# A change to a kernel

A Trainium2 kernel in raw Bass. Each change is traced through the code before it is run; then its result is given, and at the end why.

## The inputs

The reference program's inputs, by name, type and shape:

~~~text
L0_attn_x: float32 [1, 4096, 256]
L0_attn_ln_w: float32 [256]
L0_attn_ln_b: float32 [256]
L0_attn_W_in: float32 [256, 768]
L0_attn_conv_w: float32 [384, 3]
L0_attn_A: float32 [16, 16]
L0_attn_Bm: float32 [16, 384]
L0_attn_Cm: float32 [384, 16]
L0_attn_W_out: float32 [384, 256]
L0_ffn_sim_matrix: float32 [256, 16]
L0_ffn_gates: float32 [16]
L0_ffn_q_proj: float32 [16, 256, 128]
L0_ffn_k_proj: float32 [16, 256, 128]
L0_ffn_v_proj: float32 [16, 256, 128]
L0_ffn_o_proj: float32 [16, 128, 256]
L0_c: float32 [1, 256]
L0_wmod: float32 [256, 1536]
~~~

## The kernel

This version passes the check below. Parts that the changes do not touch are left out, as marked.

~~~python
from contextlib import ExitStack
import concourse.bass as bass
from concourse import mybir
F32 = mybir.dt.float32
F32R = mybir.dt.float32r
ALU = mybir.AluOpType
ACT = mybir.ActivationFunctionType
AX_X = mybir.AxisListType.X
def adaln_block_kernel(nc, x, ln_w, ln_b, w_in, conv_w, a_mat, a_mat_t, bm_t, cm_t, w_out,
                       sim, gates, q_proj, k_proj, v_proj, o_proj, cond, wmod, out):
    P = 128
    N, C = x.shape
    KC = C // P
    INNER = w_in.shape[1] // 2
    FI = INNER // P
    S = a_mat.shape[0]
    TAPS = conv_w.shape[1]
    E, _, H = q_proj.shape
    BT = 512
    TT = BT // P
    NB = N // BT
# ... lines 22 to 25 left out
    assert NB * S == P and NB % 2 == 0 and NB >= 4 and FI == 3 and KC == 2 and TT == 4 and E == 16
    assert H == P
    GT = BT * S // P
    SCAN = BT.bit_length() - 1
    X2_COLS = TT * C
    x2_dram = nc.dram_tensor("x2_scratch", (N, C), F32).ap()
# ... lines 32 to 37 left out
    def upto(i, p, per, k=0):
        return i * (2 * per) + (p * per + k)
    def wait(eng, sem, value):
        if not isinstance(value, int) or value > 0:
            eng.wait_ge(sem, value)
# ... lines 43 to 51 left out
        def wait(self):
            self.eng.wait_ge(self.sem, self.base + self.n)
# ... lines 54 to 64 left out
    with ExitStack() as whole:
# ... lines 66 to 75 left out
        modv = sb("modv", [P, 6, C])
# ... lines 77 to 79 left out
        ps = whole.enter_context(nc.psum_tensor("ps", [P, 8, 512], F32))
        memory = sb("memory", [P, 11 * C * TT + 768])
# ... lines 82 to 99 left out
        xt = carve([TT, C])
        hb = carve([TT, C])
        sg = carve([FI, BT])
        n2 = carve([TT, C], at=2 * X2_COLS)
        ht = carve([KC, BT], at=3 * X2_COLS)
        h2 = carve([TT, C])
        x2 = carve([TT, C])
        gy = carve([FI, BT])
        h2t = carve([KC, BT])
        wmod_at = taken[0]
        data = carve([FI, BT + TAPS - 1])
        cv = carve([FI, BT])
        wmod_ld = carve([KC, 6 * C], at=wmod_at)
# ... lines 113 to 117 left out
        w_third = carve([KC, 3, H], at=6 * X2_COLS + FI * BT)
# ... lines 119 to 136 left out
        powers = sb("powers", [P, SCAN, pad + P])
# ... lines 138 to 143 left out
        col_inv = sb("col_inv", [P, E])
        half_e = sb("half_e", [P, E])
        wout = sb("wout", [P, FI, C])
# ... lines 147 to 152 left out
        cw = sb("cw", [P, FI, TAPS])
        bmt = sb("bmt", [P, FI, S])
# ... lines 155 to 191 left out
        w_lo_ready = sem("w_lo_ready")
# ... lines 193 to 199 left out
        col_inv_ready = sem("col_inv_ready")
# ... lines 201 to 205 left out
        col_ss = sem("col_ss")
# ... lines 207 to 217 left out
        proj_evac = sem("proj_evac")
# ... lines 219 to 225 left out
        bu_ready = sem("bu_ready")
# ... lines 227 to 231 left out
        scan_add = sem("scan_add")
# ... lines 233 to 239 left out
        out_mm = sem("out_mm")
# ... lines 241 to 248 left out
        h2t_ready = sem("h2t_ready")
# ... lines 250 to 270 left out
        MOE_BANKS, QK_BANK = 4, 7
# ... lines 272 to 277 left out
        SCAN_AT = {1 + 2 * k: k for k in range(SCAN)}
# ... lines 279 to 290 left out
        with nc.Block() as block:
            @block.sync
            def _(sp):
# ... lines 294 to 309 left out
                for dst, src in params:
                    sp.dma_start(dst, src).then_inc(params_in, 16)
                sp.wait_ge(zeroed, 1)
                for g in range(NB):
                    rows = slice(S * g, S * g + S)
                    sp.dma_start(powers[rows, 0, pad + S * g:pad + S * g + S], a_mat_t).then_inc(a_in, 16)
                    sp.dma_start(powers_t[rows, 0, S * g:S * g + S], a_mat).then_inc(a_in, 16)
                def load_w(e0, e1):
                    for e in range(e0, e1):
                        if e >= W_BUFS:
                            sp.wait_ge(w_lo_ready, e - W_BUFS + 1)
                        for t, proj in enumerate((q_proj, k_proj, v_proj)):
                            sp.dma_start(w_staged[e % W_BUFS][:, :, t], proj[e].rearrange("(k p) h -> p k h", p=P)
                                         ).then_inc(w_in_sem[e % W_BUFS], 16)
# ... lines 324 to 345 left out
                load_w(0, 6)
                x_load(0, 1)
                load_w(6, 9)
# ... lines 349 to 357 stand in the diff
                        x_load(i + 1, p)
                    if ahead >= 1:
                        states_round(*following(i, p))
# ... lines 361 to 363 left out
                    if ahead == 0:
                        for g in range(NB - 1):
                            if g == 0:
                                sp.wait_ge(h2t_ready, NB)
# ... lines 368 to 388 left out
            def _(pool):
# ... lines 390 to 392 left out
                nc.gpsimd.memset(half_e[:], -0.5)
                nc.gpsimd.memset(eps[:], 1e-5)
                nc.gpsimd.memset(ones_f[:], 1.0).then_inc(pool_const, 1)
                pool.wait_ge(pool_const, 1)
                nc.gpsimd.affine_select(out=ident[:], in_=ones_f[:], compare_op=ALU.is_equal, fill=0.0, base=0,
                                        pattern=[[1, P]], channel_multiplier=-1).then_inc(pool_const, 1)
# ... lines 399 to 406 stand in the diff
                    link_a.done(nc.gpsimd.tensor_tensor(var_eps[:, n], mv[:, n, :, 1], eps[:], ALU.add))
                    link_a.wait()
                    nc.gpsimd.tensor_tensor(rs[:, n], var_eps[:, n], minus_half[:], ALU.pow).then_inc(rs_ready, 1)
                def first_norms(i, p):
                    link_a.block(i, p)
                    inv_std(i, p, 0)
                    inv_std(i, p, 1)
                def low_hidden(i, p):
                    pool.wait_ge(ht_ready, upto(i, p, 1, 1))
                    nc.gpsimd.tensor_tensor(xt_lo[1 - p], ht, xt_hi[1 - p].bitcast(F32), ALU.subtract
                                            ).then_inc(ht_lo_ready, 1)
                def second_norm(i, p):
                    link_b.block(i, p)
                    pool.wait_ge(mv2_ready, upto(i, p, 1, 1))
                    link_b.done(nc.gpsimd.tensor_tensor(var_eps[:, 2], mv[:, 2, :, 1], eps[:], ALU.add))
                    link_b.wait()
                    nc.gpsimd.tensor_tensor(rs[:, 2], var_eps[:, 2], minus_half[:], ALU.pow).then_inc(rs2_ready, 1)
                def residual(i, p):
                    pool.wait_ge(n2_ready, upto(i, p, 1, 1))
                    ga = modv[:, 2:3, :].to_broadcast([P, TT, C])
                    nc.gpsimd.tensor_tensor(hb, hb, ga, ALU.mult).then_inc(h_scaled, 1)
                    wait(pool, x2_out, upto(i, p, 16, 0))
                    wait(pool, h2_ready, upto(i, p, 1, 0))
                    pool.wait_ge(h_scaled, upto(i, p, 1, 1))
                    nc.gpsimd.tensor_tensor(x2, xt, hb, ALU.add).then_inc(r_ready, 1)
                def conv_out(i, p):
                    pool.wait_ge(csig_ready, upto(i, p, 1, 1))
                    nc.gpsimd.tensor_tensor(sg, sg, cv, ALU.mult).then_inc(u_ready, 1)
                def row_norms(i, p):
                    pool.wait_ge(sumsq_ready, upto(i, p, 1, 1))
                    wait(pool, w_ready, upto(i, p, 1, 0))
                    apart(pool)
                    link_b.done(nc.gpsimd.tensor_scalar(sumsq[:], sumsq[:], 1e-24, None, ALU.max))
                    link_b.wait()
                    nc.gpsimd.tensor_tensor(inv_norm[:], sumsq[:], minus_half[:], ALU.pow
                                            ).then_inc(inv_norm_ready, 1)
                    pool.wait_ge(h2t_ready, upto(i, p, 1, 1))
# ... lines 444 to 449 stand in the diff
                def pieces(ahead, c, a):
                    if ahead >= 2:
                        first_norms(*a)
                        low_hidden(*a)
                    second_norm(*c)
                    row_norms(*c)
# ... lines 456 to 462 stand in the diff
                slots(pool, slot)
            @block.scalar
            def _(act):
# ... lines 466 to 474 left out
                nc.scalar.copy(modv[:, 3], ps[:, X1, C:2 * C])
                nc.scalar.copy(modv[:, 2], ps[:, X1, 0:C]).then_inc(mod_copied, 1)
                def split_w(e0, e1):
                    for e in range(e0, e1):
                        act.wait_ge(w_in_sem[e % W_BUFS], 16 * 3 * (e // W_BUFS + 1))
                        nc.scalar.copy(w_hi[:, :, e], w_staged[e % W_BUFS]).then_inc(w_hi_ready, 1)
                def hidden(i, p):
                    act.wait_ge(n2_transposed, upto(i, p, 1, 1))
                    wait(act, moe_mm, upto(i, p, STEPS, -2 * STEPS))
                    for k in range(KC):
                        nc.scalar.activation(ht[:, k], ps[:, X1 + k, :], ACT.Identity,
                                             bias=lnb[:, k:k + 1], scale=lnw[:, k:k + 1])
# ... lines 487 to 493 stand in the diff
                        act.wait_ge(mod_mm, 1)
                        nc.scalar.mul(data[:, :, 0:TAPS - 1], ident[:, 0:FI * (TAPS - 1)].rearrange(
                            "p (f j) -> p f j", f=FI), 0.0)
# ... lines 497 to 511 stand in the diff
                    wait(act, bu_mm, upto(i, p, 1, 0))
                    act.wait_ge(ht_lo_ready, upto(i, p, 1, 1))
                    nc.scalar.activation(sg, cv, ACT.Sigmoid).then_inc(csig_ready, 1)
                def bu_store(i, p):
                    act.wait_ge(bu_mm, upto(i, p, 1, 1))
                    wait(act, bu_out, upto(i, p, 16, 0))
                    nc.scalar.copy(bu[:], ps[0:S, X1, :]).then_inc(bu_ready, 1)
                    act.wait_ge(bu_ready, upto(i, p, 1, 1))
                    act.dma_start(bu_dram[bass.ds(i * 2 + p, 1)].rearrange("a (g s) t -> s (a g) t", s=S),
                                  bu[:].rearrange("s (g t) -> s g t", g=NB)).then_inc(bu_out, 16)
                def row_squares(i, p):
                    act.wait_ge(h2_ready, upto(i, p, 1, 1))
                    wait(act, inv_norm_ready, upto(i, p, 1, 0))
                    wait(act, logits_mm, upto(i, p, 1, 0))
                    for t in range(TT):
                        ins = nc.scalar.activation(h2t[:, t // 2, (t % 2) * C:(t % 2 + 1) * C], h2[:, t], ACT.Square,
                                                   accum_out=sumsq[:, t:t + 1])
                    ins.then_inc(sumsq_ready, 1)
                def x_parts(i, p):
                    act.wait_ge(h2_transposed, upto(i, p, 1, 1))
                    act.wait_ge(sumsq_ready, upto(i, p, 1, 1))
                    src = ps[:, X1:X1 + 2, :]
                    nc.scalar.copy(h2t, src)
                    wait(act, moe_mm, upto(i, p, STEPS, -STEPS))
                    if not (isinstance(i, int) and 2 * i + p == NB - 1):
                        act.wait_ge(proj_mm, upto(i, p, 2 * FI, 4 * FI))
                    nc.scalar.copy(xt_hi[p], src).then_inc(h2t_ready, 1)
                def exp(i, p):
                    act.wait_ge(shifted_ready, upto(i, p, 1, 1))
                    nc.scalar.activation(shifted[:], shifted[:], ACT.Exp).then_inc(exp_ready, 1)
# ... lines 542 to 550 left out
                def last_tile(t):
                    tile, cols = NT - TT + t, slice(N - BT + t * P, N - BT + (t + 1) * P)
# ... lines 553 to 558 left out
                        ins.then_inc(k_hi_ready, 1)
                    nc.scalar.copy(qk_st[:, t % 2, 0], ps[:, QK_BANK, 0:P]).then_inc(qk_ready, 1)
                    act.wait_ge(qk_ready, tile + 1)
# ... lines 562 to 568 stand in the diff
                split_w(6, 9)
                def pieces(ahead, c, a, tile):
                    if ahead >= 2:
# ... lines 572 to 578 stand in the diff
                    if ahead >= 2:
                        conv_sigmoid(*a)
                    exp(*c)
                    if ahead >= 2:
# ... lines 583 to 593 stand in the diff
                    else:
                        act.wait_ge(q_in, 16)
                        act.wait_ge(moe_mm, (NB - 1) * STEPS)
# ... lines 597 to 612 left out
            def _(dve):
                link, more = Link(dve, dve_a, DVE_A), Link(dve, dve_b, DVE_B)
                taps = Link(dve, conv_link, TAPS - 2)
                tt, tr, ts = nc.vector.tensor_tensor, nc.vector.tensor_reduce, nc.vector.tensor_scalar
                def split_w(e0, e1):
                    for e in range(e0, e1):
                        dve.wait_ge(w_hi_ready, e + 1)
                        tt(w_lo[:, :, e], w_staged[e % W_BUFS], w_hi[:, :, e].bitcast(F32), ALU.subtract
                           ).then_inc(w_lo_ready, 1)
                def stats(src, n, chain):
                    for t in range(TT):
                        ins = nc.vector.bn_stats(bst[:, n, t], src[:, t])
# ... lines 625 to 630 left out
                def normalize(dst, src, n):
                    for t in range(TT):
                        ins = ts(dst[:, t], src[:, t], mv[:, n, t, 0:1], rs[:, n, t:t + 1], ALU.subtract, ALU.mult)
                    return ins
                def modulate(dst, src, n, first):
                    for t in range(TT):
                        ins = nc.vector.scalar_tensor_tensor(out=dst[:, t], in0=src[:, t], scalar=mv[:, n, t, 0:1],
                                                             in1=modv[:, first], op0=ALU.subtract, op1=ALU.mult)
                    return ins
                def shift(dst, n, second):
                    for t in range(TT):
                        ins = nc.vector.scalar_tensor_tensor(out=dst[:, t], in0=dst[:, t], scalar=rs[:, n, t:t + 1],
                                                             in1=modv[:, second], op0=ALU.mult, op1=ALU.add)
                    return ins
                def norm_piece(n, i, p):
# ... lines 646 to 649 left out
                    elif n == 1:
# ... lines 651 to 653 left out
                    elif n == 2:
# ... lines 655 to 657 left out
                    elif n == 3:
# ... lines 659 to 664 left out
                def conv_piece(j, i, p):
                    if j == 0:
                        taps.block(i, p)
                        dve.wait_ge(proj_evac, upto(i, p, 2 * FI, FI))
                    else:
                        taps.wait()
                    for f in range(FI):
                        ins = nc.vector.scalar_tensor_tensor(out=cv[:, f], in0=data[:, f, j:j + BT],
                                                             scalar=cw[:, f, j:j + 1], in1=cv[:, f],
                                                             op0=ALU.mult, op1=ALU.add)
                    if j < TAPS - 2:
                        taps.done(ins)
                    else:
                        ins.then_inc(conv_ready, 1)
# ... lines 679 to 683 left out
                def scan_step(k, i, p):
                    if k == 0 and isinstance(i, int) and i == 0 and p == 0:
                        dve.wait_ge(scan_in, 16)
                    dve.wait_ge(scan_mm, upto(i, p, SCAN, k + 1))
                    tt(scan_s[(k + 1) % 2][:], scan_s[k % 2][:], ps[:, X0, (k % 2) * GT:(k % 2 + 1) * GT], ALU.add
                       ).then_inc(scan_add, 1)
                def state_parts(i, p):
                    dve.wait_ge(scan_add, upto(i, p, SCAN, SCAN))
                    wait(dve, st_out, upto(i, p, 32, 0))
                    nc.vector.tensor_copy(s_parts[:, 0], scan_s[SCAN % 2][:]).then_inc(s_hi_ready, 1)
                    dve.wait_ge(s_hi_ready, upto(i, p, 1, 1))
                    tt(s_parts[:, 1], scan_s[SCAN % 2][:], s_parts[:, 0].bitcast(F32), ALU.subtract
                       ).then_inc(s_parts_ready, 1)
                def gate_times_y(i, p):
                    dve.wait_ge(y_mm, upto(i, p, 1, 1))
                    dve.wait_ge(proj_evac, upto(i, p, 2 * FI, 2 * FI))
                    tt(gy, gy, ps[:, X0:X0 + FI, :], ALU.mult).then_inc(gy_ready, 1)
                def op(ins):
                    more.done(ins)
                out_ps = ps[:, X0:X0 + 2, :].rearrange("p b (t c) -> p (b t) c", c=C)
                def x2_piece(n, i, p):
                    if n == 0:
                        more.block(i, p)
                        dve.wait_ge(out_mm, upto(i, p, 1, 1))
                        dve.wait_ge(r_ready, upto(i, p, 1, 1))
                        tt(x2, x2, out_ps, ALU.add).then_inc(x2_ready, 1)
                    elif n == 1:
# ... lines 711 to 714 left out
                    elif n == 2:
# ... lines 716 to 720 left out
                    elif n == 3:
# ... lines 722 to 731 left out
                def route_piece(n, i, p):
# ... lines 733 to 740 left out
                    elif n == 1:
# ... lines 742 to 747 left out
                    elif n == 2:
# ... lines 749 to 754 left out
                    elif n == 3:
# ... lines 756 to 759 left out
                    elif n == 4:
# ... lines 761 to 765 left out
                    elif n == 5:
# ... lines 767 to 770 left out
                    elif n == 6:
# ... lines 772 to 775 left out
                    elif n == 7:
# ... lines 777 to 782 left out
                    elif n == 8:
# ... lines 784 to 788 left out
                    elif n == 9:
# ... lines 790 to 797 left out
                def piece(n, kind, c, a, ahead):
                    if kind == "norm" and ahead >= 2:
                        norm_piece(n, *a)
                    elif kind == "conv" and ahead >= 2:
                        conv_piece(n, *a)
                    elif kind == "carry":
                        carry_in(*c)
                    elif kind == "gate":
                        gate_times_y(*c)
                    elif kind == "x2":
                        x2_piece(n, *c)
                    elif kind == "route":
# ... lines 810 to 814 left out
                def pow_copy(k):
                    dve.wait_ge(pow_mm, k)
                    nc.vector.tensor_copy(powers[:, k, pad:], ps[:, QK_BANK, 0:P])
                    nc.vector.tensor_copy(powers_t[:, k % 2], ps[:, QK_BANK, P:2 * P]).then_inc(pow_ready, 1)
# ... lines 819 to 834 left out
                ts(modv[:, 1], ps[:, X0, C:2 * C], 1.0, None, ALU.add)
                nc.vector.tensor_copy(modv[:, 0], ps[:, X0, 0:C])
                nc.vector.tensor_copy(modv[:, 5], ps[:, X2, C:2 * C])
                pre.done(ts(modv[:, 4], ps[:, X2, 0:C], 1.0, None, ALU.add))
# ... lines 839 to 841 left out
                ts(col_inv[:], ps[:, QK_BANK, 0:E], 1e-24, None, ALU.max).then_inc(col_ss, 1)
                norm_piece(2, 0, 0)
                pow_copy(1)
                norm_piece(3, 0, 0)
                pow_copy(2)
# ... lines 847 to 853 stand in the diff
                dve.wait_ge(mod_copied, 1)
                for n, g in enumerate((2, 5)):
                    ins = ts(g_tmp[:, n], modv[:, g], 0.0, 2.0, ALU.is_ge, ALU.mult)
# ... lines 857 to 865 left out
                    ins = nc.vector.scalar_tensor_tensor(out=modv[:, g], in0=modv[:, g], scalar=0.25,
                                                         in1=g_tmp[:, n], op0=ALU.max, op1=ALU.mult)
                ins.then_inc(mod_ready, 1)
# ... lines 869 to 876 stand in the diff
                third = slice(2 * S, 3 * S)
                tt(cm_parts[third, :], cm_ld[third, :], cm_parts[third, :].bitcast(F32), ALU.subtract
                   ).then_inc(parts_ready, 1)
                dve.wait_ge(mod_ready, 1)
                tt(wout[:], wout[:], modv[:, 2:3, :].to_broadcast([P, FI, C]), ALU.mult).then_inc(wout_ready, 1)
                dve.wait_ge(col_inv_ready, 1)
# ... lines 883 to 906 stand in the diff
                    for s in range(STEPS):
                        t, e = divmod(s, E)
                        dve.wait_ge(moe_mm, upto(i, p, STEPS, s + 1))
                        src, w, dst = ps[:, s % MOE_BANKS, 0:H3], w_cur[:, p, t, e:e + 1], acc[:, t % 2]
                        if e == 0:
# ... lines 912 to 916 left out
                            ts(dst, src, w, None, ALU.mult).then_inc(moe_acc, 1)
                        else:
                            dve.wait_ge(moe_acc, upto(i, p, STEPS, s))
                            nc.vector.scalar_tensor_tensor(out=dst, in0=src, scalar=w, in1=dst,
                                                           op0=ALU.mult, op1=ALU.add).then_inc(moe_acc, 1)
                        if ahead:
# ... lines 923 to 925 left out
                            if s in SCAN_AT:
                                scan_step(SCAN_AT[s], *c)
                                if SCAN_AT[s] == SCAN - 1:
# ... lines 929 to 931 left out
                        elif s >= MAX_FROM and (s - MAX_FROM) % 2 == 1 and (s - MAX_FROM) // 2 < MAX_EARLY:
# ... lines 933 to 935 left out
            def _(pe):
# ... lines 937 to 948 left out
                def next_power(k):
                    pe.wait_ge(pow_ready, k)
                    m, mt = powers[:, k - 1, pad:], powers_t[:, (k - 1) % 2]
                    nc.tensor.matmul(ps[:, QK_BANK, 0:P], mt, m, start=True, stop=True)
                    nc.tensor.matmul(ps[:, QK_BANK, P:2 * P], m, mt, start=True, stop=True).then_inc(pow_mm, 1)
                def n2_transposes(i, p):
                    pe.wait_ge(n2_ready, upto(i, p, 1, 1))
                    for k in range(KC):
                        for t in range(TT):
# ... lines 958 to 966 stand in the diff
                    for k in range(KC):
                        for n, (a, b) in enumerate(((win_hi, xt_hi), (win_hi, xt_lo), (win_lo, xt_hi))):
# ... lines 969 to 978 stand in the diff
                    ins.then_inc(bu_mm, 1)
                def carry_piece(i, p):
                    pe.wait_ge(w_ready, upto(i, p, 1, 0))
                    pe.wait_ge(s_parts_ready, upto(i, p, 1, 0))
                    nc.tensor.matmul(ps[0:S, X0, P:P + 1], powers[:, 0, pad + P - S:pad + P],
                                     scan_s[SCAN % 2][:, GT - 1:GT], start=True, stop=True).then_inc(carry_mm, 1)
                def scan_piece(k, i, p, first=False):
                    d = 1 << k
                    if k:
                        pe.wait_ge(scan_add, upto(i, p, SCAN, k))
                    elif first:
# ... lines 990 to 992 left out
                    src, dst = scan_s[k % 2], ps[:, X0, (k % 2) * GT:(k % 2 + 1) * GT]
                    if d < GT:
                        nc.tensor.matmul(dst[:, d:GT], pw_m(k), src[:, 0:GT - d], start=True, stop=True)
                        ins = nc.tensor.matmul(dst[:, 0:d], pw_m(k, 1), src[:, GT - d:GT], start=True, stop=True)
                    else:
                        ins = nc.tensor.matmul(dst, pw_m(k, d // GT), src[:], start=True, stop=True)
                    ins.then_inc(scan_mm, 1)
                def y_piece(i, p, ahead):
                    pe.wait_ge(st_in, upto(i, p, 48, 48))
                    pe.wait_ge(bu_ready, upto(i, p, 1, 1))
                    if ahead >= 2:
                        pe.wait_ge(ht_ready, upto(i, p, 1, 2))
                    for f in range(FI):
# ... lines 1006 to 1008 left out
                def out_piece(i, p):
                    pe.wait_ge(gy_ready, upto(i, p, 1, 1))
                    for t in range(TT):
                        dst = ps[:, X0 + t // 2, (t % 2) * C:(t % 2 + 1) * C]
                        for f in range(FI):
                            ins = nc.tensor.matmul(dst, gy[:, f, t * P:(t + 1) * P], wout[:, f, :],
                                                   start=(f == 0), stop=(f == FI - 1))
                    ins.then_inc(out_mm, 1)
                def h2_transposes(i, p):
                    pe.wait_ge(h2_ready, upto(i, p, 1, 1))
                    if not (isinstance(i, int) and 2 * i + p == NB - 1):
                        pe.wait_ge(proj_evac, upto(i, p, 2 * FI, 4 * FI))
# ... lines 1021 to 1025 left out
                def logits_piece(i, p):
                    pe.wait_ge(h2t_ready, upto(i, p, 1, 1))
# ... lines 1028 to 1045 left out
                                     start=True, stop=True).then_inc(max_mm, 1)
                pe.wait_ge(col_ss, 1)
                for k in range(1, 3):
# ... lines 1049 to 1077 stand in the diff
                    pe.wait_ge(xlo_ready, upto(i, p, 1, 1))
                    for s in range(STEPS):
                        t, e = divmod(s, E)
                        wait(pe, moe_acc, upto(i, p, STEPS, s - MOE_BANKS + 1))
                        rows = slice(t * P, (t + 1) * P)
                        for k in range(KC):
                            for n, (x_part, w_part) in enumerate(((xt_hi, w_hi), (xt_hi, w_lo), (xt_lo, w_hi))):
                                ins = nc.tensor.matmul(
                                    ps[:, s % MOE_BANKS, 0:H3], x_part[p][:, k, rows],
# ... lines 1087 to 1093 stand in the diff
                                carry_piece(*c)
                            if s in SCAN_AT:
                                scan_piece(SCAN_AT[s], *c)
# ... lines 1097 to 1104 left out
                        if ahead >= 2:
                            if s == PE_TRANSPOSE_N2:
                                n2_transposes(*a)
                            if PE_PROJECT <= s < PE_PROJECT + 2 * FI:
                                project(s - PE_PROJECT, *a)
                            if s == PE_BU:
                                input_term(*a)
# ... lines 1112 to 1121 left out
        o_hi = sb("o_hi", [P, E, C], F32R)
        o_lo = sb("o_lo", [P, E, C], F32R)
        o_stage = k_t.rearrange("p (e c) -> p e c", e=E)
        PB = 3
# ... lines 1126 to 1133 left out
        w_out_s = sb("w_out_s", [P, 2, TT, E])
        y = carve([2, C], at=2 * N + 4 * BT)
        yo = carve([2, C], at=2 * N + 4 * BT + 2 * C)
        x2b = sb("x2b", [P, TT, C])
# ... lines 1138 to 1159 left out
        y_acc = sem("y_acc")
# ... lines 1161 to 1163 left out
        tail_scaled = sem("tail_scaled")
        tail_summed = sem("tail_summed")
        tail_acc = sem("tail_acc")
        tail_joined = sem("tail_joined")
        out_done = [sem("out_done0"), sem("out_done1")]
        S_BANK, MAX_BANK, O_BANK, Y_BANK, NEG_BANK = 0, 2, 3, 5, 7
        MAX_BANKS = (MAX_BANK, NEG_BANK)
        SUM_BANK = Y_BANK
# ... lines 1172 to 1175 left out
        MAX_DONE = max(j for j in range(NT) if MAX_AT[j]) + 1
        O_FROM = 2 * NB
        LAG = 2
# ... lines 1179 to 1184 stand in the diff
        def n_act(j):
            return sum(by_act(m) for m in range(j))
        def n_dve(j):
            return j - n_act(j)
# ... lines 1189 to 1203 left out
        with nc.Block() as block:
# ... lines 1205 to 1223 left out
            def _(pool):
                def finish_tile(i, p, t):
                    pool.wait_ge(y_acc, upto(i, p, TT * E, (t + 1) * E))
# ... lines 1227 to 1232 left out
                def body(i, p, first, last):
                    for j in range(NT):
# ... lines 1235 to 1243 left out
                        if not first and j % PAIRS == LAG + 1 and j >= PAIRS:
                            finish_tile(*before(i, p), j // PAIRS - 1)
                    if not first:
                        finish_tile(*before(i, p), TT - 1)
                def finish():
                    done = 0
                    for j in range(NT):
                        if not by_act(j):
                            continue
                        t, a = j // PAIRS, n_act(j)
                        halves = [pf[:, a % PB, n * C:(n + 1) * C] for n in range(2)]
                        total = act_part[:, t % 2]
                        pool.wait_ge(tail_scaled, a + 1)
# ... lines 1257 to 1267 left out
            def _(act):
# ... lines 1269 to 1289 left out
                def body(i, p, first, last):
                    more = not last and not (isinstance(i, int) and i == NB // 2 - 1)
                    for j in range(NT):
                        if more and j == PB:
                            load_q(i + 1, p)
                        if first and j % 2 == 1 and j // 2 < NB - 2:
                            split_v(j // 2 + 2)
                        if first and j == O_FROM:
                            act.wait_ge(o_in, 16)
                        if first and O_FROM <= j < O_FROM + E // 2:
                            pair = slice(2 * (j - O_FROM), 2 * (j - O_FROM) + 2)
# ... lines 1301 to 1317 left out
                def finish():
# ... lines 1319 to 1321 left out
                    for j in range(NT):
                        if not by_act(j):
                            continue
                        t, a = j // PAIRS, n_act(j)
                        act.wait_ge(o_mm, (NB - 1) * NT + j + 1)
                        if a >= PB:
                            before_it = a - PB + 1
                            act.wait_ge(tail_summed, 2 * before_it - (before_it + len(ACT_PAIRS) - 1) // len(ACT_PAIRS))
# ... lines 1330 to 1336 stand in the diff
            def _(dve):
                def split_q(i, p):
                    dve.wait_ge(q_hi_ready, upto(i, p, 1, 1))
                    nc.vector.tensor_tensor(q_lo[:, p], q_st[:, p], q_hi[:, p].bitcast(F32), ALU.subtract
                                            ).then_inc(q_lo_ready, 1)
                def low_k(g):
                    dve.wait_ge(k_hi_ready, g + 1)
                    keys = slice(g * BT, (g + 1) * BT)
                    nc.vector.tensor_tensor(k_lo[:, keys], k_t[:, keys], k_hi[:, keys].bitcast(F32), ALU.subtract
                                            ).then_inc(k_lo_ready, 1)
                def low_v(g):
                    dve.wait_ge(v_hi_ready, g + 1)
                    keys = slice(g * TT, (g + 1) * TT)
                    nc.vector.tensor_tensor(v_lo[:, keys], v_all[:, keys], v_hi[:, keys].bitcast(F32), ALU.subtract
                                            ).then_inc(v_lo_ready, 1)
                def low_o(n):
                    dve.wait_ge(o_hi_ready, n + 1)
                    pair = slice(2 * n, 2 * n + 2)
# ... lines 1355 to 1379 left out
                def accumulate(i, p, j):
                    t, pair = divmod(j, PAIRS)
                    dve.wait_ge(o_mm, upto(i, p, NT, j + 1))
                    for n in range(2):
                        e = 2 * pair + n
                        src, w = ps[:, Y_BANK + j % 2, n * C:(n + 1) * C], w_out_s[:, p, t, e:e + 1]
                        if e == 0:
                            wait(dve, yo_ready, upto(i, p, TT, t - 1))
                            nc.vector.tensor_scalar(y[:, t % 2], src, w, None, ALU.mult).then_inc(y_acc, 1)
                        else:
                            dve.wait_ge(y_acc, upto(i, p, TT * E, t * E + e))
                            nc.vector.scalar_tensor_tensor(out=y[:, t % 2], in0=src, scalar=w, in1=y[:, t % 2],
                                                           op0=ALU.mult, op1=ALU.add).then_inc(y_acc, 1)
# ... lines 1393 to 1396 left out
                def softmax_sums(i, p):
# ... lines 1398 to 1400 left out
                    nc.vector.tensor_tensor(w_out_s[:, p], w_all[:, tiles(i, p, 0, TT), :],
                                            inv_sum[:].to_broadcast([P, TT, E]), ALU.mult).then_inc(w_out_ready, 1)
                    dve.wait_ge(w_out_ready, upto(i, p, 1, 1))
                def body(i, p, first, last):
                    for j in range(NT + LAG):
                        if first and j // 2 < NB - 1:
                            (low_v if j % 2 else low_k)(j // 2 + 1)
                        if first and O_FROM < j <= O_FROM + E // 2:
# ... lines 1409 to 1418 left out
                        if not first:
# ... lines 1420 to 1425 left out
                def finish():
# ... lines 1427 to 1430 left out
                    def join(t, chain):
                        dve.wait_ge(tail_summed, (t + 1) * ADDS)
                        dve.wait_ge(tail_acc, chain)
# ... lines 1434 to 1442 left out
                    for j in range(NT):
                        if by_act(j):
                            continue
                        t, pair = divmod(j, PAIRS)
# ... lines 1447 to 1453 stand in the diff
                                else:
                                    dve.wait_ge(yo_scaled, NT - TT + t - 1)
                                nc.vector.tensor_scalar(y[:, t % 2], src, w, None, ALU.mult).then_inc(tail_acc, 1)
                            else:
                                dve.wait_ge(tail_acc, chain)
                                nc.vector.scalar_tensor_tensor(out=y[:, t % 2], in0=src, scalar=w, in1=y[:, t % 2],
                                                               op0=ALU.mult, op1=ALU.add).then_inc(tail_acc, 1)
# ... lines 1461 to 1466 left out
            def _(pe):
# ... lines 1468 to 1480 left out
                def scores(i, p, j):
# ... lines 1482 to 1485 left out
                    keys, dst = slice(j * P, (j + 1) * P), ps[:, S_BANK + j % 2, :]
                    nc.tensor.matmul(dst, k_hi[:, keys], q_hi[:, p], start=True, stop=False)
                    nc.tensor.matmul(dst, k_hi[:, keys], q_lo[:, p], start=False, stop=False)
                    nc.tensor.matmul(dst, k_lo[:, keys], q_hi[:, p], start=False, stop=False)
                    nc.tensor.matmul(dst, ones_r[:], neg_row[:, p], start=False, stop=True).then_inc(s_mm, 1)
                def values(i, p, j):
# ... lines 1492 to 1494 left out
                    dst, buf = ps[:, O_BANK + p, :], j % PB
                    nc.tensor.matmul(dst, v_hi[:, j], p_hi[:, buf], start=(j == 0), stop=False)
                    nc.tensor.matmul(dst, v_lo[:, j], p_hi[:, buf], start=False, stop=False)
                    nc.tensor.matmul(dst, v_hi[:, j], p_lo[:, buf], start=False, stop=(j == NT - 1)).then_inc(pv_mm, 1)
                def sums(i, p):
                    pe.wait_ge(p_summed, upto(i, p, NT, NT))
                    wait(pe, y_acc, upto(i, p, TT * E, 0))
# ... lines 1502 to 1505 left out
                def project(i, p, j, tail=False):
                    t, pair = divmod(j, PAIRS)
                    if j == 0:
# ... lines 1509 to 1520 stand in the diff
                                               start=(n == 0), stop=(n == 2))
                    ins.then_inc(o_mm, 1)
                def start():
# ... lines 1524 to 1528 left out
                def body(i, p, first, last):
                    for j in range(NT + LAG):
                        if first and j % TT == 0 and j < NT:
                            pe.wait_ge(k_lo_ready, j // TT + 1)
                        if first and j % TT == LAG:
# ... lines 1534 to 1541 left out
                        if not first and j == 1:
                            sums(*before(i, p))
                        if not first and j >= LAG:
                            project(*before(i, p), j - LAG)
                        if j >= LAG:
                            values(i, p, j - LAG)
                    if first:
                        pe.wait_ge(o_lo_ready, E // 2)
                def finish():
                    sums(NB // 2 - 1, 1)
                    for j in range(NT):
                        project(NB // 2 - 1, 1, j, tail=True)
# ... lines 1554 to 1578 left out
~~~

## The check

Each version is built for the chip and then run in the instruction-level simulator with its race detector on. The run must end, and the outputs must be finite and agree with the reference within bounds. A version can fail by a data race, a semaphore race, a deadlock, NaN or inf, wrong values, a read of memory that it has not written, or a refusal by the build. The simulator fills memory that was never written with NaN and refuses most reads of bytes that still belong to an earlier tile.

## Change 1, to the kernel above

~~~diff
--- before.py
+++ after.py
@@ -349,9 +349,8 @@
                 scan_load(0, 0)
                 load_w(9, 12)
                 states_round(0, 0)
-                load_w(12, 15)
+                load_w(12, E)
                 x2_store(0, 0)
-                load_w(15, E)
                 scan_load(0, 1)
                 def slot(i, p, ahead):
                     if ahead >= 2:
@@ -399,8 +398,6 @@
                 for e in range(E):
                     ins = nc.gpsimd.memset(rank[:, :, e], float(E - e))
                 ins.then_inc(pool_const, 1)
-                pool.wait_ge(col_ss, 1)
-                nc.gpsimd.tensor_tensor(col_inv[:], col_inv[:], half_e[:], ALU.pow).then_inc(col_inv_ready, 1)
                 link_a, link_b = Link(pool, pool_a, POOL_A), Link(pool, pool_b, POOL_B)
                 def inv_std(i, p, n):
                     pool.wait_ge(mv_ready, upto(i, p, 2, n + 1))
@@ -444,6 +441,8 @@
                     nc.gpsimd.tensor_tensor(xt_lo[p], h2t, xt_hi[p].bitcast(F32), ALU.subtract
                                             ).then_inc(xlo_ready, 1)
                 first_norms(0, 0)
+                pool.wait_ge(col_ss, 1)
+                nc.gpsimd.tensor_tensor(col_inv[:], col_inv[:], half_e[:], ALU.pow).then_inc(col_inv_ready, 1)
                 pool.wait_ge(win_free, 1)
                 pool.wait_ge(mod_ready, 1)
                 residual(0, 0)
@@ -456,7 +455,12 @@
                     if ahead >= 2:
                         conv_out(*a)
                         residual(*a)
-                pieces(2, (0, 0), (0, 1))
+                first_norms(0, 1)
+                low_hidden(0, 1)
+                conv_out(0, 1)
+                second_norm(0, 0)
+                row_norms(0, 0)
+                residual(0, 1)
                 def slot(i, p, ahead):
                     if ahead:
                         pieces(ahead, following(i, p), (i + 1, p))
@@ -487,7 +491,7 @@
                         ins = nc.scalar.activation(xt_hi[1 - p][:, k], ps[:, X1 + k, :], ACT.Identity,
                                                    bias=lnb[:, k:k + 1], scale=lnw[:, k:k + 1])
                     ins.then_inc(ht_ready, 1)
-                def project_out(i, p, first=False):
+                def data_out(i, p, first=False):
                     wait(act, conv_ready, upto(i, p, 1, 0))
                     wait(act, u_ready, upto(i, p, 1, 0))
                     if first:
@@ -497,15 +501,18 @@
                     else:
                         nc.scalar.copy(data[:, :, 0:TAPS - 1], data[:, :, BT:BT + TAPS - 1]).then_inc(halo_ready, 1)
                         act.wait_ge(halo_ready, upto(i, p, 1, 0))
-                    for f in range(2 * FI):
+                    evacuate_projection(0, FI, i, p)
+                def gates_out(i, p):
+                    wait(act, out_mm, upto(i, p, 1, 0))
+                    evacuate_projection(FI, 2 * FI, i, p)
+                def evacuate_projection(f0, f1, i, p):
+                    for f in range(f0, f1):
                         act.wait_ge(proj_mm, upto(i, p, 2 * FI, f + 1))
                         src = ps[:, X0 + (f + 2) % 3, :]
                         if f < FI:
                             nc.scalar.copy(data[:, f, TAPS - 1:], src)
                             nc.scalar.mul(cv[:, f], src, cw[:, f, TAPS - 1:TAPS]).then_inc(proj_evac, 1)
                         else:
-                            if f == FI:
-                                wait(act, out_mm, upto(i, p, 1, 0))
                             nc.scalar.activation(gy[:, f - FI], src, ACT.Sigmoid).then_inc(proj_evac, 1)
                 def conv_sigmoid(i, p):
                     act.wait_ge(conv_ready, upto(i, p, 1, 1))
@@ -562,7 +569,8 @@
                     act.dma_start(qk_dram[:, 0, cols], qk_st[:, t % 2, 0]).then_inc(qk_out[t % 2], 16)
                 split_w(0, 3)
                 hidden(0, 0)
-                project_out(0, 0, first=True)
+                data_out(0, 0, first=True)
+                gates_out(0, 0)
                 conv_sigmoid(0, 0)
                 split_w(3, 6)
                 bu_store(0, 0)
@@ -572,7 +580,8 @@
                         hidden(*a)
                     tile(0)
                     if ahead >= 2:
-                        project_out(*a)
+                        data_out(*a)
+                        gates_out(*a)
                     tile(1)
                     row_squares(*c)
                     x_parts(*c)
@@ -583,11 +592,18 @@
                         bu_store(*a)
                     tile(2)
                     tile(3)
-                def more_weights(t):
-                    split_w(9 + 3 * t, min(12 + 3 * t, E))
-                    if t == 1:
-                        act.wait_ge(w_lo_ready, 15)
-                pieces(2, (0, 0), (0, 1), more_weights)
+                hidden(0, 1)
+                split_w(9, 12)
+                data_out(0, 1)
+                conv_sigmoid(0, 1)
+                split_w(12, 15)
+                gates_out(0, 1)
+                bu_store(0, 1)
+                split_w(15, E)
+                act.wait_ge(w_lo_ready, 15)
+                row_squares(0, 0)
+                x_parts(0, 0)
+                exp(0, 0)
                 def slot(i, p, ahead):
                     if ahead:
                         pieces(ahead, following(i, p), (i + 1, p), lambda t: evacuate(i, p, t))
@@ -847,7 +863,7 @@
                 dve.wait_ge(win_hi_ready, 1)
                 tt(win_lo, win, win_hi.bitcast(F32), ALU.subtract).then_inc(win_free, 1)
                 norm_piece(4, 0, 0)
-                for k in range(3, 6):
+                for k in range(3, 5):
                     pow_copy(k)
                 dve.wait_ge(ht_ready, 1)
                 tt(xt_lo[1], ht, xt_hi[1].bitcast(F32), ALU.subtract).then_inc(ht_lo_ready, 1)
@@ -869,8 +885,7 @@
                 split_w(0, 3)
                 for n in range(TAPS - 1):
                     conv_piece(n, 0, 0)
-                for k in range(6, SCAN):
-                    pow_copy(k)
+                pow_copy(5)
                 dve.wait_ge(csig_ready, 1)
                 tt(sg, sg, cv, ALU.mult).then_inc(u_ready, 1)
                 dve.wait_ge(cm_hi_ready, 1)
@@ -883,24 +898,26 @@
                 for k in range(KC):
                     ins = tt(sn[:, k], simt[:, k], col_inv[:], ALU.mult)
                 ins.then_inc(sn_ready, 1)
+                for k in range(6, SCAN):
+                    pow_copy(k)
                 for n in range(NORM_PIECES):
                     norm_piece(n, 0, 1)
-                    if n == 0:
+                    if n == 3:
                         split_w(3, 6)
                 split_w(6, 9)
                 for k in range(SCAN):
                     scan_step(k, 0, 0)
                 state_parts(0, 0)
+                for n in range(TAPS - 1):
+                    conv_piece(n, 0, 1)
                 split_w(9, 12)
                 gate_times_y(0, 0)
+                split_w(12, 15)
                 for n in range(X2_PIECES):
                     x2_piece(n, 0, 0)
-                for n in range(TAPS - 1):
-                    conv_piece(n, 0, 1)
-                split_w(12, 15)
+                split_w(15, E)
                 for n in range(ROUTE_PIECES):
                     route_piece(n, 0, 0)
-                split_w(15, E)
                 def slot(i, p, ahead):
                     c, a = following(i, p), (i + 1, p)
                     dve.wait_ge(w_ready, upto(i, p, 1, 1))
@@ -958,9 +975,12 @@
                             ins = nc.tensor.transpose(ps[:, X1 + k, t * P:(t + 1) * P],
                                                       n2[:, t, k * P:(k + 1) * P], ident[:])
                     ins.then_inc(n2_transposed, 1)
-                def project(f, i, p):
+                def project(f, i, p, early=False):
                     if f == 0:
                         pe.wait_ge(ht_lo_ready, upto(i, p, 1, 1))
+                        if early:
+                            pe.wait_ge(scan_add, upto(i, p, SCAN, 0))
+                    if f == (FI if early else 0):
                         wait(pe, x2_ready, upto(i, p, 1, 0))
                     wait(pe, proj_evac, upto(i, p, 2 * FI, f - 2))
                     cols = slice(f * P, (f + 1) * P)
@@ -969,10 +989,11 @@
                             ins = nc.tensor.matmul(ps[:, X0 + (f + 2) % 3, :], a[:, k, cols], b[1 - p][:, k, :],
                                                    start=(k == 0 and n == 0), stop=(k == KC - 1 and n == 2))
                     ins.then_inc(proj_mm, 1)
-                def input_term(i, p):
+                def input_term(i, p, first=False):
                     pe.wait_ge(u_ready, upto(i, p, 1, 1))
                     pe.wait_ge(proj_evac, upto(i, p, 2 * FI, 2 * FI))
-                    wait(pe, h2t_ready, upto(i, p, 1, 0))
+                    if not first:
+                        wait(pe, h2t_ready, upto(i, p, 1, 0))
                     for f in range(FI):
                         ins = nc.tensor.matmul(ps[0:S, X1, :], bmt[:, f, :], sg[:, f, :],
                                                start=(f == 0), stop=(f == FI - 1))
@@ -1049,29 +1070,34 @@
                     next_power(k)
                 pe.wait_ge(mod_copied, 1)
                 n2_transposes(0, 0)
-                for k in range(3, 6):
+                for k in range(3, 5):
                     next_power(k)
                 pe.wait_ge(win_free, 1)
                 for f in range(2 * FI):
                     project(f, 0, 0)
+                next_power(5)
+                input_term(0, 0)
                 for k in range(6, SCAN):
                     next_power(k)
-                input_term(0, 0)
                 pe.wait_ge(bu_ready, 1)
                 n2_transposes(0, 1)
                 pe.wait_ge(pow_ready, SCAN)
                 for k in range(SCAN):
                     scan_piece(k, 0, 0, first=True)
+                for f in range(FI):
+                    project(f, 0, 1, early=True)
                 pe.wait_ge(parts_ready, 1)
                 pe.wait_ge(wout_ready, 1)
+                pe.wait_ge(proj_evac, 3 * FI)
                 y_piece(0, 0, 2)
                 out_piece(0, 0)
-                for f in range(2 * FI):
-                    project(f, 0, 1)
+                for f in range(FI, 2 * FI):
+                    project(f, 0, 1, early=True)
+                input_term(0, 1, first=True)
+                pe.wait_ge(bu_ready, 2)
                 h2_transposes(0, 0)
                 pe.wait_ge(sn_ready, 1)
                 logits_piece(0, 0)
-                input_term(0, 1)
                 pe.wait_ge(w_lo_ready, E)
                 def slot(i, p, ahead):
                     c, a = following(i, p), (i + 1, p)
@@ -1087,7 +1113,7 @@
                                     w_part[:, k, e].rearrange("p t h -> p (t h)"),
                                     start=(k == 0 and n == 0), stop=(k == KC - 1 and n == 2))
                         ins.then_inc(moe_mm, 1)
-                        if e == 3 and t:
+                        if e == 4 and t:
                             qk_transposes(i, p, t - 1)
                         if ahead:
                             if s == 0:
@@ -1179,6 +1205,7 @@
         PAIRS = E // 2
         assert TT * PAIRS == NT and TT * KG == NT
         ACT_PAIRS = (1, 3, 5)
+        TAIL_BANKS = (5, 6, 0, 1, 2, 7)
         act_part = p_sum[:, 0].rearrange("p (a c) -> p a c", a=2)
         def by_act(j):
             return j % PAIRS in ACT_PAIRS
@@ -1330,7 +1357,8 @@
                         for n in range(2):
                             e = 2 * (j % PAIRS) + n
                             ins = nc.scalar.mul(pf[:, a % PB, n * C:(n + 1) * C],
-                                                ps[:, Y_BANK + j % 2, n * C:(n + 1) * C], w_out_s[:, 1, t, e:e + 1])
+                                                ps[:, TAIL_BANKS[j % len(TAIL_BANKS)], n * C:(n + 1) * C],
+                                                w_out_s[:, 1, t, e:e + 1])
                         ins.then_inc(tail_scaled, 1)
                 cycle(act, start, body, finish)
             @block.vector
@@ -1447,7 +1475,8 @@
                         dve.wait_ge(o_mm, (NB - 1) * NT + j + 1)
                         for n in range(2):
                             e = 2 * pair + n
-                            src, w = ps[:, Y_BANK + j % 2, n * C:(n + 1) * C], w_out_s[:, 1, t, e:e + 1]
+                            src = ps[:, TAIL_BANKS[j % len(TAIL_BANKS)], n * C:(n + 1) * C]
+                            w = w_out_s[:, 1, t, e:e + 1]
                             if e == 0:
                                 if t < 2:
                                     dve.wait_ge(yo_ready, NT - TT)
@@ -1509,12 +1538,16 @@
                         pe.wait_ge(ot_lo_ready, upto(i, p, 1, 1))
                         pe.wait_ge(inv_sum_ready, upto(i, p, 1, 1))
                     if tail:
-                        if j >= 2:
-                            wait(pe, tail_acc, 2 * n_dve(j - 1))
-                            wait(pe, tail_scaled, n_act(j - 1))
+                        held = j - len(TAIL_BANKS) + 1
+                        if held > 0:
+                            wait(pe, tail_acc, 2 * n_dve(held))
+                            wait(pe, tail_scaled, n_act(held))
+                        elif j < 2:
+                            pe.wait_ge(y_acc, (NB - 1) * TT * E)
                     else:
                         wait(pe, y_acc, upto(i, p, TT * E, 2 * (j - 1)))
-                    rows, dst = slice(t * P, (t + 1) * P), ps[:, Y_BANK + j % 2, :]
+                    rows = slice(t * P, (t + 1) * P)
+                    dst = ps[:, TAIL_BANKS[j % len(TAIL_BANKS)] if tail else Y_BANK + j % 2, :]
                     for n, (a, b) in enumerate(((ot_hi, o_hi), (ot_hi, o_lo), (ot_lo, o_hi))):
                         ins = nc.tensor.matmul(dst, a[:, p, rows],
                                                b[:, 2 * pair:2 * pair + 2].rearrange("p e c -> p (e c)"),
~~~

### Trace

1. Hunks in order.
- Sync: `load_w(12, E)` now precedes `x2_store(0, 0)`; `w_staged`, `w_in_sem`, `w_lo_ready`.
- Pool: `col_inv` power moves behind `first_norms(0, 0)`; the prologue `pieces` is unrolled with `conv_out(0, 1)` before `second_norm(0, 0)`.
- Scalar: `project_out` splits into `data_out` and `gates_out`; new order for `hidden`, `split_w`, `bu_store(0, 1)`, `row_squares`, `x_parts`, `exp`.
- Vector: `pow_copy(5..8)` later; `split_w(3, 6)` after norm piece 3; `conv_piece(·, 0, 1)` before `gate_times_y(0, 0)`; `split_w(15, E)` before routing.
- PE: early `project`, a `first` flag in `input_term`, new prologue order, `e == 4` for `qk_transposes`.
- Tail: six banks `TAIL_BANKS` replace two.

2. Does the staging order lock up? The `w_staged` list is left out. `w_third` starts at 6*1024+1536 = 7680, exactly where `h2t` starts, and the wait for `w_lo_ready` 15 protects e = 14. That fits W_BUFS = 3, which is also the tightest case suggested by the groups of three.
Loads 6..8 need w_lo 4..6, given by `split_w(3, 6)` after norm piece 3 of (0,1). That piece needs `x_load(0, 1)`, issued earlier, and Pool's `first_norms(0, 1)`, which precedes any wait on scan or routing. Scalar issues its `split_w(3, 6)` before `bu_store(0, 0)`. `scan_load(0, 0)` follows loads 6..8.
Loads 9..11 need w_lo 7..9, given before the scan. Loads 12..14 need 10..12, given after the (0,1) convolution. Load 15 needs 13, given after `gate_times_y(0, 0)`, whose states come from `states_round(0, 0)`, ahead of those loads. No cycle appears in the printed waits.

3. Does `split_w(15, E)` before routing lock Vector? Scalar reaches its copy after `gates_out(0, 1)` and `bu_store(0, 1)`. Gates need `proj_mm` 10..12, behind `x2_ready` 1, already given by x2 piece 0. `bu_store` needs `u_ready` 2 from Pool's `conv_out(0, 1)`, which needs `csig_ready` 2, issued by Scalar before `split_w(12, 15)`. Pool's `second_norm(0, 0)` follows `conv_out(0, 1)`, so x2's later pieces get their power too. Closed.

4. Powers. `next_power(k)` waits `pow_ready` k. With `pow_ready` reaching SCAN = 9 after `pow_copy(8)`, `pow_copy(k)` gives k+1. PE `next_power(5)` follows the six projections; Vector `pow_copy(5)` follows convolution (0,0), needing `proj_evac` 3. `u_ready` 1 comes after it, then `input_term(0, 0)`. `next_power(6)` needs 6; `next_power(7)` needs `pow_copy(6)`, behind `col_inv_ready`. Pool gives that after `first_norms(0, 0)`, which needs norm statistics only. The bank alternates strictly between PE and Vector.

5. Early projection banks. The `modv` reads suggest X1 = X0+1 and X2 = X0+2. For (0,1): f = 0 writes X0+2 after `proj_evac` 4, whose previous projection was f = 3; f = 1 writes X0 after 5; f = 2 writes X0+1 after 6. `scan_add` 9 closes Vector's last scan read in X0. `ht_lo_ready` 2 follows `ht_ready` 2, so Scalar's reads of the n2 transposes in X1, X2 are finished. `y_piece` then waits `proj_evac` 9, so all three banks are evacuated before being overwritten. f = 3 waits `x2_ready` 1, which follows `gy_ready` and the read of `out_ps`. The counts are 7, 8, 9 for f = 3, 4, 5. Closed.

6. Is `gy` of (0,0) overwritten before use? `data_out(0, 1)` writes only `data` and `cv`, after `conv_ready` 1 and `u_ready` 1. `gates_out(0, 1)` waits `out_mm` 1, after both the gate product and the output matmul. In later slots both functions run back to back, keeping the old waits.

7. Aliases. `sg` occupies 2048..3584, `n2` 2048..3072, `ht` 3072..4096. `hidden(0, 1)` follows `bu_store(0, 0)`, which waited `bu_mm` 1, so `sg` is free. `conv_sigmoid(0, 1)` waits `ht_lo_ready` 2 before writing `sg` over `ht`; the transposes had finished reading `n2`. `row_squares` writes `h2t` over `w_third` after w_lo 15, while e = 15 uses buffer 0.

8. `input_term(0, 1, first=True)` drops `h2t_ready` 1. That wait kept X1 away from the h2 transposes' reader. Now the transposes follow: `proj_evac` 12 precedes `input_term`, and `bu_ready` 2 precedes `h2_transposes(0, 0)`. `x_parts` waits `proj_mm` 12 before writing `xt_hi[0]`, which projection (0,1) reads. Closed.

9. Pool: `residual(0, 1)` is behind `row_norms(0, 0)` and waits `x2_out` 16 and `h2_ready` 1. The x2 store waits for nothing from this residual. `link_a` and `link_b` chains stay in block order.

10. `e == 4 and t`: at s = 16t+4, PE has already waited `moe_acc` 16t+1, so accumulator t-1 is complete. For t = 1 the call moves from s = 19 to 20. Could a PE piece at 19, 35 or 51 wait on Scalar work behind `tile(t-1)`? The positions such as PE_PROJECT are left out; the printed lines show no such cycle.

11. Tail banks. For j = 6, held = 1: `tail_acc` 2*n_dve(1) = 2 and n_act(1) = 0; tile 0 used bank 5, consumed by Vector. For j = 7, held = 2: n_act(2) = 1 frees bank 6. For j = 31, held = 26 covers tile 25, and both map to index 1. Readers use the same `j % 6`.
First uses: banks 0, 1 held scores, whose readers finished before `p_lo_ready` NT, awaited in `values`. Banks 2 and 7 held maxima and the negated row; the final scores consumed that row before the tail. Bank 5 held sums, closed by `inv_sum_ready` at j = 0. The new `y_acc` wait is 7*64 = 448, equal to the one in `sums`. Banks 3, 4 are untouched.

12. Weighing. No printed line gives a race, cycle or unwritten read. The riskiest new access is `y_piece(0, 0, 2)` overwriting the three banks just used by the early projection; `pe.wait_ge(proj_evac, 3 * FI)` closes it. The residual risk is the unseen slot positions around `e == 4`. The forecast is a pass.

Verdict before the run: it passes the check (chance of passing: 80 in 100).

### Result

The version passed the check.

## Why change 1 passed

A near version deadlocked:

~~~text
DeadlockException: Deadlock detected!
simulate(): machine quiescent with 18 timeline(s) still parked — deadlock:
  Core 0: ACT waits for PE, PE waits for ACT.
  The program has branches, so an instruction said to be still to come may never run.
  Core 0: ACT is stuck at I-985 (EventSemaphore, just before kernel.py:525): bu_mm (Sem144) is 1 and must be >= 2. PE I-6051 (Matmult, kernel.py:997) would add 1, but comes 2 instructions after I-6049, where PE is stuck; 4 more instructions would add to it.
[cut]
~~~

From that version to this one:

~~~diff
--- before.py
+++ after.py
@@ -990,8 +990,9 @@
                                                    start=(k == 0 and n == 0), stop=(k == KC - 1 and n == 2))
                     ins.then_inc(proj_mm, 1)
-                def input_term(i, p):
+                def input_term(i, p, first=False):
                     pe.wait_ge(u_ready, upto(i, p, 1, 1))
                     pe.wait_ge(proj_evac, upto(i, p, 2 * FI, 2 * FI))
-                    wait(pe, h2t_ready, upto(i, p, 1, 0))
+                    if not first:
+                        wait(pe, h2t_ready, upto(i, p, 1, 0))
                     for f in range(FI):
                         ins = nc.tensor.matmul(ps[0:S, X1, :], bmt[:, f, :], sg[:, f, :],
@@ -1093,5 +1094,5 @@
                 for f in range(FI, 2 * FI):
                     project(f, 0, 1, early=True)
-                input_term(0, 1)
+                input_term(0, 1, first=True)
                 pe.wait_ge(bu_ready, 2)
                 h2_transposes(0, 0)
~~~

The place most likely to break is the `bu_mm` handshake in the new prologue. Scalar runs `bu_store(0, 1)` before `x_parts(0, 0)`. `bu_store` waits `bu_mm` 2, which only `input_term(0, 1)` gives. In the near version `input_term(0, 1)` first waits `h2t_ready` at upto(0, 1, 1, 0) = 1. The first increment comes from `x_parts(0, 0)`, later on Scalar. That call also waits `h2_transposed` 1, and PE issues `h2_transposes(0, 0)` after `input_term(0, 1)`, so the cycle is closed.

The message has ACT stuck on `bu_mm` at 1, needing 2, with PE stuck at I-6049, two instructions before I-6051, which would add it. PE's semaphore is not printed, but the message says that PE waits for ACT, and removing the `h2t_ready` wait, which Scalar feeds, is the only difference between this version and the one that passed. PE was therefore stuck on `h2t_ready`.

`input_term(0, 1, first=True)` removes that wait. X1 stays safe. Its previous writer is projection f = 5, bank X0 + (5 + 2) % 3 = X0 + 1, and `proj_evac` 12 is awaited. `pe.wait_ge(bu_ready, 2)` holds the h2 transposes until Scalar has copied X1. The rule comes from the code: in-order streams may not each wait for an increment further down the other. In the kernel before the change the wait was harmless, because `input_term(0, 1)` followed `h2_transposes(0, 0)` and Scalar ran `x_parts` before `bu_store`.

The trace in hindsight. Step 8 decided it: it found the removed wait and closed X1 with `proj_evac` 12 and `bu_ready` 2. It missed the wait's other effect, the Scalar and PE cycle it would form in this order, and step 3 traced `bu_store(0, 1)` only to `u_ready` 2. Recounts agree: NT = 32 and NB = 8 from the assertion, `y_acc` 448, held = 26 at j = 31, early projection waits 4 to 9. Step 2 guessed W_BUFS = 3, and step 7 used it; steps 5, 9, 10 and 11 also leaned partly on left-out lines. The pass settles the doubts about the staging order and `e == 4` for the simulator; a chip run is not run.

To carry over. When a prologue reorders work between two in-order engines, recheck each old bank-protection wait in a reused helper: find whether its increment now lies behind the other engine's wait for that helper, and what guards the bank if the wait is dropped.
